# A change to a kernel

A Trainium2 kernel in raw Bass. Each change is traced through the code before it is run; then its result is given, and at the end why.

## The inputs

From the reference program:

~~~python
kernel_name = 'mk_gnn_ffn_d1_gnn_r32_bd2e38'
~~~

The reference program's inputs, by name, type and shape:

~~~text
x: float32 [3125, 256]
src: int32 [53125]
dst: int32 [53125]
L0_gnn_w: float32 [1]
L0_gnn_W1: float32 [64, 256]
L0_gnn_W2: float32 [32, 64]
L0_gnn_W3: float32 [256, 32]
L0_ffn_gamma: float32 [256]
L0_ffn_beta: float32 [256]
L0_ffn_Wr: float32 [256, 8]
L0_ffn_br: float32 [8]
L0_ffn_W1: float32 [8, 256, 512]
L0_ffn_b1: float32 [8, 512]
L0_ffn_W2: float32 [8, 512, 256]
L0_ffn_b2: float32 [8, 256]
~~~

## The kernel

This version passes the check below. Parts that the changes do not touch are left out, as marked.

~~~python
from contextlib import ExitStack
import concourse.bass as bass
from concourse import mybir
from concourse.alu_op_type import AluOpType as ALU
F32 = mybir.dt.float32
BF16 = mybir.dt.bfloat16
F16 = mybir.dt.float16
I32 = mybir.dt.int32
ACT = mybir.ActivationFunctionType
AX = mybir.AxisListType
P = 128
N = 3125
E = 53125
D = 256
T = 125
NT = N // T
G = 5
NG = NT // G
F1, F2 = 64, 32
EC = E // T
# ... lines 21 to 23 left out
CH = P
# ... lines 25 to 27 left out
NBUF = 3
NC = -(-NQ // WB)
MAX_ROUNDS = -(-E // CH)
NX = 8
DW = D + 2
H = 512
KD, KH = D // P, H // P
NB = (2 * N + NX * (P - 1)) // P
MIN_QUADS = -(-(-(-2 * N // P)) // 4)
MAX_QUADS = NB // 4
EPS = 1e-5
MAGIC = 12582912.0
HALF_RANGE = 2048
NO_EDGE = -2.0e5
BIG = 3.0e38
# ... lines 43 to 57 stand in the diff
        count_up = sb("count_up", [P, P], BF16)
        part = sb("part", [P, 1], F32)
        later = sb("later", [P, P], BF16)
        ones16 = sb("ones16", [P, P], BF16)
        ones = sb("ones", [P, P], F32)
# ... lines 63 to 65 left out
        b1_rows = sb("b1_rows", [NX * KH, P], F32)
        b1T = sb("b1T", [P, NX, KH], F32)
        gW1T = sb("gW1T", [P, KD, F1], F32)
        gW2T = sb("gW2T", [F1, F2], F32)
        gW3T = sb("gW3T", [P, D], F32)
        h2T = sb("h2T", [P, G, T], F32)
        wr_sb = sb("wr_sb", [P, KD, NX], F32)
        wr_gam = sb("wr_gam", [P, KD, NX], F32)
        br_sb = sb("br_sb", [T, NX], F32)
        br_bet = sb("br_bet", [T, NX], F32)
        gamT = sb("gamT", [P, KD], F32)
        betT = sb("betT", [P, KD], F32)
        w_sb = sb("w_sb", [P, 1], F32)
        tile1 = sb("tile1", [T, NT], F32)
        ex_m8 = sb("ex_m8", [T, NT, NX], F32)
# ... lines 81 to 86 stand in the diff
        hi_bias = sb("hi_bias", [P, 3], F32)
        rounds_f = sb("rounds_f", [1, 4], F32)
        rounds_i = sb("rounds_i", [1, 1], I32)
        psum = ctx.enter_context(nc.psum_tensor("psum", [P, 8, 512], F32))
        acc = psum[:, 0:4, :].rearrange("p b c -> p (b c)")
        L = {n: sem("load_" + n) for n in ("dst", "src", "nextrow", "small", "few", "experts")}
        x_in = [sem(f"load_x{g}") for g in range(NG)]
        c_pool, c_dve, c_pe = sem("const_pool"), sem("const_dve"), sem("const_pe")
        c_act, c_more = sem("const_act"), sem("const_more")
        link_dve, link_round, link_late = sem("link_dve"), sem("link_round"), sem("link_late")
        hi_got, kl_ready, kl_stored = sem("hi_got"), sem("kl_ready"), sem("kl_stored")
        crossing, rows_psum, rows_used = sem("crossing"), sem("rows_psum"), sem("rows_used")
        unsorted_dve, unsorted_pe = sem("unsorted_dve"), sem("unsorted_pe")
        start_dve, start_pe, size_dve, size_pe = sem("start_dve"), sem("start_pe"), sem("size_dve"), sem("size_pe")
        idx_ready, got_key = sem("idx_ready"), sem("got_key")
        rounds_ready = sem("rounds_ready")
        gW1_centred, var_ready, std_ready, rstd_ready = sem("gW1_centred"), sem("var_ready"), sem("std_ready"), sem("rstd_ready")
        xT_psum, xT_sb, z_psum, z_sb = sem("xT_psum"), sem("xT_sb"), sem("z_psum"), sem("z_sb")
        res_sum, zhi, zrest, zmid, zsplit = sem("res_sum"), sem("zhi"), sem("zrest"), sem("zmid"), sem("zsplit")
        keyT_psum, keyT_sb = sem("keyT_psum"), sem("keyT_sb")
        onehots, win_psum, win_sb = sem("onehots"), sem("win_psum"), sem("win_sb")
        at_in, applied, cts_pad = [[sem(f"at_in{i}_{k}") for k in range(2)] for i in range(NBUF)], sem("applied"), sem("cts_pad")
        y_ready, yT_psum, yT_sb = sem("y_ready"), sem("yT_psum"), sem("yT_sb")
        h2_psum, h2_sb, h3_psum = sem("h2_psum"), sem("h2_sb"), sem("h3_psum")
        tok_var, tok_std, tok_scale, tok_norm = sem("tok_var"), sem("tok_std"), sem("tok_scale"), sem("tok_norm")
        h3_used = sem("h3_used")
        res_stored, wgt_exp, wgt_ready = sem("res_stored"), sem("wgt_exp"), sem("wgt_ready")
        tok_stored, tokT_psum, tokT_sb = sem("tok_stored"), sem("tokT_psum"), sem("tokT_sb")
        wr_ready, bias_psum, logit_psum = sem("wr_ready"), sem("bias_psum"), sem("logit_psum")
        bias_sb, logit_sb = sem("bias_sb"), sem("logit_sb")
# ... lines 117 to 123 stand in the diff
        down_psum, biased, down_sb = sem("down_psum"), sem("biased"), sem("down_sb")
        w_masked, w_ready = sem("w_masked"), sem("w_ready")
        scattered = [sem(f"scattered{i}") for i in range(4)]
# ... lines 127 to 133 stand in the diff
        std = sb("std", [T, NT], F32, early)
        rstd = sb("rstd", [T, NT], F32, early)
        scale = sb("scale", [T, 2, NT], F32, early)
        xT = sb("xT", [P, 2, 3, 2 * KD * T], F32, early)
        zres = sb("zres", [T, NT, F1], F32, early)
        z3 = sb("z3", [T, NT, 3, F1], BF16, early)
# ... lines 140 to 148 stand in the diff
        one16 = sb("one16", [T, 1], F16, prep)
        begun = sb("begun", [T, NW], F16, prep)
        passed = sb("passed", [T, NW], F16, prep)
        crossed = sb("crossed", [T, NW], F16, prep)
        next_f = sb("next_f", [T, 1], F32, prep)
        hi_f = sb("hi_f", [T, EC], F32, prep)
        kl_f = sb("kl_f", [T, EC, 2], F32, prep)
        inv = sb("inv", [T, 3], F32, prep)
        pad = sb("pad", [1, 2 * CH], F32, prep)
        cnt = sb("cnt", [T, 4, NG], F32, prep)
        junk = sb("junk", [T, EC], F32, prep)
        mean_w = sb("mean_w", [F1, 2], F32, prep)
        flag = sb("flag", [P, 2], F32, prep)
        start_row = sb("start_row", [NG, T + 1], F32, prep)
        size_row = sb("size_row", [NG, T], F32, prep)
        largest_size = sb("largest_size", [NG, 1], F32, prep)
# ... lines 165 to 185 stand in the diff
        mlp = ExitStack()
        y1 = sb("y1", [T, NT, F1], F32, mlp)
        y1T = sb("y1T", [F1, G, T], F32, mlp)
        stats2 = sb("stats2", [T, NT, 6], F32, mlp)
        mv2 = sb("mv2", [T, NT, 2], F32, mlp)
# ... lines 191 to 193 left out
        tokT = sb("tokT", [P, KD, G, T], F32, mlp)
        mlp.close()
        route = ExitStack()
        rt = [sb(f"rt{i}", [T, NT, NX], F32, route) for i in range(4)]
        mask = sb("mask", [T, 2, NT, NX], F32, route)
        sel = sb("sel", [T, NT, NX], BF16, route)
        tot = sb("tot", [P, NX, NT], F32, route)
        blk = sb("blk", [P, 4, NX], F32, route)
        pos = sb("pos", [T, 2, NT], F32, route)
        pblk = sb("pblk", [T, 2, NT], F32, route)
        pblk16 = sb("pblk16", [T, 2, NT, 2], BF16, route)
        plane16 = sb("plane16", [T, 2, NT, 2], BF16, route)
        tile16 = sb("tile16", [T, NT, 2], BF16, route)
        pairno16 = sb("pairno16", [T, 2, NT, 2], BF16, route)
        oh_lane = sb("oh_lane", [T, 2, NT, P], BF16, route)
        oh_blk = sb("oh_blk", [T, 2, NT, NB], BF16, route)
        oh_val = sb("oh_val", [T, 2, 2, NT, NB], BF16, route)
        slot = sb("slot", [P, 6, NB], F32, route)
        pair_no = sb("pair_no", [T, 2], F32, route)
        spare_lane = sb("spare_lane", [T, 2, 2, NX], F32, route)
        spare_lane16 = sb("spare_lane16", [T, 2 * NX, 2], BF16, route)
        oh_spare = sb("oh_spare", [T, 2, NX, P], BF16, route)
        owns16 = sb("owns16", [T, NX, NB], BF16, route)
        spare_val = sb("spare_val", [T, 2, NX, NB], BF16, route)
# ... lines 218 to 230 stand in the diff
            def done(ins):
                st["n"] += 1
                ins.then_inc(s, 1)
            def settle():
                eng.wait_ge(s, st["base"] + st["n"])
            def start(base):
                st["base"], st["n"] = base, 0
# ... lines 238 to 241 left out
        def load_x(eng, g):
            spread(eng, res[:, g * G:(g + 1) * G, :], x_t[:, g * G:(g + 1) * G, :], x_in[g])
        PAIRS = ((0, 2), (2, 4), (4, 5))
        Z_BANK = (7, 0, 1, 2, 4)
        FILLED = [len(range(i, NT, NBUF)) for i in range(NBUF)]
# ... lines 247 to 259 left out
        tok_t = tok_dram[0:N, :].rearrange("(t p) d -> p t d", p=T)
        block = ctx.enter_context(nc.Block())
        def later_tiles(eng, body):
            with eng.Fori(0, (NT - 4) // NBUF) as i:
                for par in range(NBUF):
                    body(NBUF * i + NBUF + par, i + 1, par)
            body(NT - 1, (NT - 1) // NBUF, (NT - 1) % NBUF)
        def middle_quads(eng):
            return eng.value_load(quads_i[0:1, 0:1], min_val=MIN_QUADS - 3, max_val=MAX_QUADS - 3)
        def all_blocks(eng, middle, body):
            for b in range(8):
                body(b, b % 4, b // 4, False)
            with eng.Fori(2, middle + 2) as i:
                for j in range(4):
                    body(4 * i + j, j, i, False)
            for j in range(4):
                body(4 * (middle + 2) + j, j, middle + 2, True)
        def static(b):
            return isinstance(b, int)
        @block.sync
        def _(sp):
            edges_of = {n: v.rearrange("(p c) -> p c", c=EC) for n, v in (("dst", dst), ("src", src))}
            spread(sp, edge_i[:, 0, :], edges_of["dst"], L["dst"])
            spread(sp, edge_i[:, 1, :], edges_of["src"], L["src"])
            sp.dma_start(gW1_sb[:], gW1).then_inc(L["small"], 16)
            sp.dma_start(gW2_sb[:], gW2).then_inc(L["small"], 16)
            sp.dma_start(gW3_sb[:], gW3.rearrange("(a p) f -> p a f", p=P)).then_inc(L["small"], 16)
            sp.dma_start(b1_rows[:], b1.rearrange("e (c p) -> (e c) p", p=P)).then_inc(L["small"], 16)
            sp.dma_start(next_i[0:T - 1, :], edges_of["dst"][1:T, 0:1], allow_slow_non_contiguous=True).then_inc(L["nextrow"], 16)
            load_x(sp, 1)
            load_x(sp, 3)
            sp.wait_ge(kl_ready, 2)
            spread(sp, kl_dram[0:E, :].rearrange("(p c) k -> p (c k)", c=EC), kl_f[:].rearrange("p c k -> p (c k)"), kl_stored)
            sp.dma_start(kl_dram[E:E + CH, :].rearrange("(a c) k -> a (c k)", a=1), pad[:]).then_inc(kl_stored, 16)
            sp.dma_start(wr_sb[:], Wr.rearrange("(a p) e -> p a e", p=P)).then_inc(L["few"], 16)
            sp.dma_start(w_sb[:], gnn_w.rearrange("(a b) -> a b", a=1).broadcast_to([P, 1])).then_inc(L["few"], 16)
            for to, from_ in ((gamT, gamma), (betT, beta)):
                sp.dma_start(to[:], from_.rearrange("(k p) -> p k", p=P), allow_slow_non_contiguous=True).then_inc(L["few"], 16)
            sp.dma_start(br_sb[:], br.rearrange("(a d) -> a d", a=1).broadcast_to([T, NX])).then_inc(L["few"], 16)
            sp.wait_ge(cts_pad, 1)
            sp.wait_ge(rounds_ready, 1)
            n_rounds = sp.value_load(rounds_i[0:1, 0:1], min_val=1, max_val=MAX_ROUNDS)
            with sp.Fori(0, n_rounds) as r:
                def turn(kt, i, par, first=False):
                    sp.wait_ge(win_sb, r * NT * NC + (kt + 1) * NC)
                    sp.nop(nofuse=True)
                    sp.wait_ge(applied, SET + r * NT + (0 if first else kt - 2))
                    sp.nop(nofuse=True)
                    for half, (h0, h1) in enumerate(PARTS):
                        sp.dma_start_transpose(at[:, par, h0:h1, :], cts[:, par, h0:h1, :].rearrange(
                            "p h d -> p (h d)")).then_inc(at_in[par][half], 16)
                for kt in range(NBUF):
                    turn(kt, 0, kt, True)
                later_tiles(sp, turn)
            sp.wait_ge(got_key, (n_rounds + 1) * 16 * NG)
            sp.nop(nofuse=True)
            sp.wait_ge(y_ready, 1)
            sp.dma_start(w1_sb[:].rearrange("p e k h -> p (e k) h"),
                         W1.rearrange("e (k p) h -> p (e k) h", p=P)).then_inc(L["experts"], 16)
            sp.dma_start(w2_sb[:].rearrange("p e k h -> p (e k) h"),
                         W2.rearrange("e (k p) h -> p (e k) h", p=P)).then_inc(L["experts"], 16)
            sp.dma_start(b2_sb[:], b2.rearrange("(a e) h -> a e h", a=1).broadcast_to([P, NX, D])).then_inc(L["experts"], 16)
            for g in range(NG):
                sp.wait_ge(h3_used, (g + 1) * len(H3))
                spread(sp, out_t[:, g * G:(g + 1) * G, :], res[:, g * G:(g + 1) * G, :], res_stored)
            sp.dma_start(tok_dram[N:N + 1, :], zero_row[:]).then_inc(tok_stored, 16)
            for g in range(NG):
# ... lines 327 to 332 stand in the diff
                      allow_small_or_imprecise_dtypes=True).then_inc(c_pool, 1)
            pool.iota(part[:], pattern=[[0, 1]], base=0, channel_multiplier=1,
                      allow_small_or_imprecise_dtypes=True).then_inc(c_pool, 1)
            pool.iota(key_thr[:], pattern=[[NT * WD, NW]], base=-NT * HALF_RANGE, channel_multiplier=0,
                      allow_small_or_imprecise_dtypes=True).then_inc(c_pool, 1)
            pool.iota(dst_thr[:], pattern=[[T * WD, NG]], base=-HALF_RANGE, channel_multiplier=WD,
                      allow_small_or_imprecise_dtypes=True).then_inc(c_pool, 1)
# ... lines 340 to 344 left out
            pool.memset(eps2[:], EPS * EPS).then_inc(c_pool, 1)
            pool.memset(pad[:], NO_EDGE).then_inc(c_pool, 1)
            pool.memset(start_f[:, NG:NG + 1], float(E)).then_inc(c_pool, 1)
            pool.memset(gW3T[:], 0.0).then_inc(c_more, 1)
            pool.memset(h2T[:].rearrange("p t n -> p (t n)"), 0.0).then_inc(c_more, 1)
# ... lines 350 to 355 stand in the diff
                      allow_small_or_imprecise_dtypes=True).then_inc(c_more, 1)
            pool.iota(ex_m8[:], pattern=[[0, NT], [1, NX]], base=-NX, channel_multiplier=0,
                      allow_small_or_imprecise_dtypes=True).then_inc(c_more, 1)
            pool.iota(count_up[:], pattern=[[1, P]], base=0, channel_multiplier=0,
                      allow_small_or_imprecise_dtypes=True).then_inc(c_more, 1)
            def gather_edges():
                for g in range(NG):
                    pool.indirect_dma_start(out=gath[:, g, :, :].rearrange("p c k -> p (c k)"), out_offset=None,
                                            in_=kl_dram,
                                            in_offset=bass.IndirectOffsetOnAxis(ap=start_i[:, g:g + 1], axis=0)
# ... lines 366 to 369 left out
            pool.wait_ge(rounds_ready, 1)
            n_rounds = pool.value_load(rounds_i[0:1, 0:1], min_val=1, max_val=MAX_ROUNDS)
            with pool.Fori(0, n_rounds) as r:
                pool.wait_ge(idx_ready, r + 2)
                pool.wait_ge(keyT_psum, (r + 1) * 4)
# ... lines 375 to 424 stand in the diff
        def _(act):
            for g in (0, 2, 4):
                load_x(act, g)
            act.wait_ge(c_pool, 12)
            act.wait_ge(L["src"], 32)
            act.activation(hi_f[:], edge_i[:, 1, :], ACT.Identity, bias=hi_bias[0:T, 0:1], scale=1.0 / T).then_inc(hi_got, 1)
# ... lines 431 to 436 left out
            act.wait_ge(c_more, 2)
            act.copy(gW3T[0:F2, :], psum[0:F2, 7, 160:160 + D]).then_inc(c_act, 1)
            act.copy(b1T[:].rearrange("p e c -> p (e c)"), psum[:, 7, 416:416 + NX * KH]).then_inc(c_act, 1)
            def copy_xT(g):
                if g >= 2:
                    act.wait_ge(z_psum, g - 1)
                for i, (t0, t1) in enumerate(PAIRS):
                    n, k = (t1 - t0) * KD * T, g * len(PAIRS) + i
# ... lines 445 to 471 left out
            n_rounds = act.value_load(rounds_i[0:1, 0:1], min_val=1, max_val=MAX_ROUNDS)
            with act.Fori(0, n_rounds) as r:
# ... lines 474 to 477 left out
                def window(kt, par, c):
# ... lines 479 to 483 left out
                    act.copy(cts[:, par, :, d0:d0 + nw * WD].rearrange("p h (b d) -> p b h d", b=nb),
# ... lines 485 to 516 left out
            def copy_tokT(g):
                for t in range(G):
                    act.wait_ge(tokT_psum, g * G + t + 1)
                    act.copy(tokT[:, :, t, :], psum[:, TURN[(g * G + t) % len(TURN)], 0:KD * T].rearrange(
                        "p (k n) -> p k n", k=KD)).then_inc(tokT_sb, 1)
# ... lines 522 to 543 left out
            act.wait_ge(slots_ready, 1)
            def copy_w1(b, j):
# ... lines 546 to 548 left out
                act.copy(w1_now[:, j % 2, :, :].rearrange("p k h -> p (k h)"),
                         w1_sb[:, ds(e, 1), :, :].rearrange("p a k h -> p (a k h)")).then_inc(w1_copied, 1)
# ... lines 551 to 559 left out
            all_blocks(act, middle_quads(act), block)
        @block.tensor
        def _(pe):
# ... lines 563 to 565 left out
            for k in range(KD):
                pe.transpose(psum[:, 7, k * F1:(k + 1) * F1], gW1_sb[:, k * P:(k + 1) * P], ident[0:F1, 0:F1])
            pe.transpose(psum[0:F1, 7, 2 * F1:2 * F1 + F2], gW2_sb[:], ident[0:F2, 0:F2])
            for k in range(KD):
                last = pe.transpose(psum[0:F2, 7, 160 + k * P:160 + (k + 1) * P], gW3_sb[:, k, :], ident[:])
            last = pe.transpose(psum[:, 7, 416:416 + NX * KH], b1_rows[:], ident[0:NX * KH, 0:NX * KH])
            last.then_inc(c_pe, 1)
            def turn_x_rows(g):
                pe.wait_ge(x_in[g], 32)
                for i, (t0, t1) in enumerate(PAIRS):
# ... lines 576 to 578 left out
                    for t in range(t0, t1):
                        for k in range(KD):
                            c = ((t - t0) * KD + k) * T
                            last = pe.transpose(psum[:, 5 + n % 2, c:c + T], res[:, g * G + t, k * P:(k + 1) * P], ident[0:T, 0:T])
                    last.then_inc(xT_psum, 1)
            def first_layer(g):
                for i, (t0, t1) in enumerate(PAIRS):
                    pe.wait_ge(xT_sb, g * len(PAIRS) + i + 1)
                    for t in range(t0, t1):
                        for k in range(KD):
                            c = ((t - t0) * KD + k) * T
                            last = pe.matmul(psum[0:T, Z_BANK[g], t * F1:(t + 1) * F1], xT[:, g % 2, i, c:c + T], gW1T[:, k, :],
                                             start=(k == 0), stop=(k == KD - 1))
                last.then_inc(z_psum, 1)
            def crossing_rows():
                pe.wait_ge(crossing, 2)
                for g in range(NG):
                    grp = slice(g * T, (g + 1) * T)
                    pe.matmul(psum[0:T, g, 0:EC + 1], crossed[:, grp], dst16[:], start=True, stop=True)
                    pe.matmul(psum[0:T, g, EC + 1:EC + 2], passed[:, grp], one16[:], start=True, stop=True).then_inc(rows_psum, 1)
# ... lines 599 to 613 left out
            turn_x_rows(3)
            pe.wait_ge(size_dve, 1)
            pe.matmul(psum[0:1, 3, 0:NG], largest_size[:], ident[0:NG, 0:NG], start=True, stop=True).then_inc(size_pe, 1)
            first_layer(3)
            turn_x_rows(4)
# ... lines 619 to 625 stand in the diff
                pe.matmul(psum[:, 5, :], ones16[0:1, :], zeros16[:], start=True, stop=True).then_inc(s_, 1)
            pe.wait_ge(zsplit, NG)
            n_rounds = pe.value_load(rounds_i[0:1, 0:1], min_val=1, max_val=MAX_ROUNDS)
            with pe.Fori(0, n_rounds) as r:
                pe.wait_ge(got_key, (r + 1) * 16 * NG)
                for a in range(2):
                    for g in range(NG):
                        last = pe.transpose(psum[:, 4 + 2 * a + g // 4, (g % 4) * T:(g % 4 + 1) * T], gath[:, g, :, a],
# ... lines 634 to 637 left out
                def window(kt, par, c, early):
                    if c == 0:
                        pe.wait_ge(onehots, (r * NT + kt + 1) * 4)
                    if not early:
# ... lines 642 to 647 left out
                def apply(kt, i, par, c):
                    if c % 2 == 0:
                        pe.wait_ge(*at_count(r, i, par, c // 2))
                    for h in range(*SHARES[c]):
                        for k in range(3):
                            last = pe.matmul(acc[:, h * F1:(h + 1) * F1], at[0:T, par, h, :],
                                             z3[:, ds(kt, 1), k, :].rearrange("p a f -> p (a f)"),
# ... lines 655 to 657 left out
                for kt in range(NBUF):
# ... lines 659 to 662 left out
                def tile(kt, i, par):
                    for c in range(NC):
                        window(kt, par, c, False)
                        apply(kt - 2, i if par == 2 else i - 1, (par + 1) % NBUF, c)
                later_tiles(pe, tile)
                for kt in (NT - 2, NT - 1):
                    for c in range(NC):
                        apply(kt, kt // NBUF, kt % NBUF, c)
# ... lines 671 to 745 left out
            pe.wait_ge(slots_ready, 1)
            def turn_x(b, j, i):
                pe.wait_ge(xg_in[j], 16 * (i + 1))
# ... lines 749 to 764 left out
            def down_mm(b, j):
                e = pe.value_load(ebi[0:1, ds(b, 1)], min_val=0, max_val=NX - 1)
                pe.wait_ge(gelu_sb, b + 1)
                if not (static(b) and b < 2):
                    pe.wait_ge(down_sb, b - 1)
# ... lines 770 to 786 left out
            middle = middle_quads(pe)
# ... lines 788 to 790 left out
        def _(dve):
# ... lines 792 to 800 left out
            dve.tensor_scalar(ident[:], iota[:], part[:], None, ALU.is_equal).then_inc(c_dve, 1)
            dve.tensor_scalar(later[:], iota[:], part[:], None, ALU.is_gt).then_inc(c_dve, 1)
# ... lines 803 to 825 left out
            dve.scalar_tensor_tensor(kl_f[:, :, 0], dst16[:, 0:EC], float(NT), hi_f[:], ALU.mult, ALU.add).then_inc(kl_ready, 1)
            dve.scalar_tensor_tensor(kl_f[:, :, 1], hi_f[:], -float(T), edge_i[:, 1, :], ALU.mult, ALU.add).then_inc(kl_ready, 1)
# ... lines 828 to 844 left out
            done(dve.tensor_tensor(cnt[:, 1, :], cnt[:, 0, :], psum[0:T, 0:NG, EC], ALU.mult))
            settle()
            dve.scalar_tensor_tensor(cnt[:, 2, :], psum[0:T, 0:NG, EC + 1], float(EC), cnt[:, 1, :], ALU.mult, ALU.add).then_inc(rows_used, 1)
            scales(0)
            done(dve.tensor_tensor(junk[0:T, 0:EC - 1], dst16[:, 0:EC - 1], dst16[:, 1:EC], ALU.is_gt))
            dve.wait_ge(L["nextrow"], 16)
            done(dve.tensor_scalar(next_f[0:T - 1, :], next_i[0:T - 1, :], -float(HALF_RANGE), None, ALU.add))
            settle()
            done(dve.tensor_reduce(inv[:, 0:1], junk[0:T, 0:EC - 1], AX.X, ALU.add))
            done(dve.tensor_tensor(inv[0:T - 1, 1:2], dst16[0:T - 1, EC - 1:EC], next_f[0:T - 1, :], ALU.is_gt))
# ... lines 855 to 890 left out
            done(dve.scalar_tensor_tensor(rounds_f[:, 0:1], flag[0:1, 0:1], float(E), rounds_f[:, 1:2], ALU.mult, ALU.add))
            settle()
            floor_of(rounds_f[:, 2:3], rounds_f[:, 0:1], CH - 0.5, 1.0 / CH)
# ... lines 894 to 900 left out
            scales(4)
            for g in range(2, NG):
                rest_of_hi(g)
                rest_of_mid(g - 1)
            rest_of_mid(NG - 1)
# ... lines 906 to 912 stand in the diff
            dve.wait_ge(got_key, 16 * NG)
            for par in range(NBUF):
                last = dve.memset(cts[:, par, :, T:P], 0.0)
            last.then_inc(cts_pad, 1)
            with dve.Fori(0, n_rounds) as r:
                start(r)
                dve.wait_ge(got_key, (r + 1) * 16 * NG)
                for i, (w0, w1) in enumerate(((0, 4 * T), (4 * T, NW))):
                    dve.wait_ge(keyT_psum, r * 4 + i + 1)
                    shape = [P, w1 - w0, 2]
                    dve.tensor_tensor(keyT[:, 0, w0:w1, :], psum[:, 4 + i, 0:w1 - w0].unsqueeze(2).broadcast_to(shape),
                                      key_thr[:, w0:w1].unsqueeze(2).broadcast_to(shape), ALU.subtract).then_inc(keyT_sb, 1)
                done(dve.tensor_scalar(start_f[:, 0:NG], start_f[:, 0:NG], float(CH), float(E), ALU.add, ALU.min))
# ... lines 926 to 928 left out
                def onehot(kt, par, i):
# ... lines 930 to 932 left out
                    shape = [P, q1 - q0, n // 2, 2]
                    keys = keyT[:, a, ds(kt * NQ + q0, q1 - q0), :]
                    counts = count_up[:, 0:n].rearrange("p (n w) -> p n w", w=2)
                    dve.tensor_tensor(to[:, par, q0:q1, :].rearrange("p q (n w) -> p q n w", w=2),
                                      counts.unsqueeze(1).broadcast_to(shape), keys.unsqueeze(2).broadcast_to(shape),
# ... lines 938 to 942 left out
                for kt in range(NBUF):
# ... lines 944 to 950 left out
            for t in range(NT):
                dve.tensor_scalar(res[:, t, :], res[:, t, :], scale[:, 0, t:t + 1], scale[:, 1, t:t + 1],
# ... lines 953 to 959 left out
            def residual_group(g):
                for i in range(len(H3)):
                    dve.wait_ge(h3_psum, g * len(H3) + i + 1)
                    for t in range(2 * i, min(2 * i + 2, G)):
                        c = (t % 2) * D
                        last = dve.scalar_tensor_tensor(res[:, g * G + t, :], psum[0:T, H3[i], c:c + D], 0.0,
                                                        res[:, g * G + t, :], ALU.max, ALU.add)
                    last.then_inc(h3_used, 1)
                dve.wait_ge(h3_used, (g + 1) * len(H3))
            def moments2(g):
                for t in range(g * G, (g + 1) * G):
                    done(dve.bn_stats(stats2[:, t, :], res[:, t, :]))
# ... lines 972 to 992 left out
            def top_two(t0, t1):
                ts, n = slice(t0, t1), t1 - t0
                shape = [T, n, NX]
# ... lines 996 to 1008 left out
                dve.tensor_tensor(logit[:, ts, :], psum[0:T, 3, P + t0 * NX:P + t1 * NX].rearrange("p (t e) -> p t e", e=NX),
                                  br_bet[:].unsqueeze(1).broadcast_to(shape), ALU.add).then_inc(logit_sb, 1)
# ... lines 1011 to 1020 left out
            def weights(t0, t1):
# ... lines 1022 to 1025 left out
                done(dve.reciprocal(tok[:, ts, D], top[:, 0, ts]))
                settle()
                dve.tensor_tensor(tok[:, ts, D + 1], tok[:, ts, D], top[:, 3, ts], ALU.mult).then_inc(wgt_ready, 1)
# ... lines 1029 to 1045 left out
            done(dve.tensor_scalar(blk[:, 3, :], blk[:, 2, :], float(P), None, ALU.mult))
# ... lines 1047 to 1053 left out
            for k in range(2):
# ... lines 1055 to 1057 left out
                done(dve.tensor_scalar(pair_no[:, k:k + 1], part[0:T, :], 2.0, float(k), ALU.mult, ALU.add))
            settle()
            floor_of(pblk[:], pos[:], 0.5, 1.0 / P)
            def twice(v):
                return v.unsqueeze(len(v.shape)).broadcast_to(list(v.shape) + [2])
# ... lines 1063 to 1067 left out
            done(dve.scalar_tensor_tensor(plane16[:], twice(pblk[:]), -float(P), twice(pos[:]), ALU.mult, ALU.add))
            settle()
            for k in range(2):
# ... lines 1071 to 1077 left out
                done(dve.tensor_tensor(halves_of(oh_blk[:, k]), counts(NB), over(pblk16[:, k], NB), ALU.is_equal))
                settle()
                done(dve.tensor_tensor(halves_of(oh_val[:, k, 0]), halves_of(oh_blk[:, k]), over(tile16[:], NB), ALU.mult))
                dve.tensor_tensor(halves_of(oh_val[:, k, 1]), halves_of(oh_blk[:, k]), over(pairno16[:, k], NB),
                                  ALU.mult).then_inc(pair_oh, 1)
            done(dve.tensor_tensor(ebt[:], iota[:, 0:NB].unsqueeze(2).broadcast_to([P, NB, NX]),
                                   blk[:, 1, :].unsqueeze(1).broadcast_to([P, NB, NX]), ALU.is_ge))
            settle()
            done(dve.tensor_reduce(ebf[:], ebt[:], AX.X, ALU.add))
            floor_of(quads_f[:, 0:1], blk[0:1, 1, NX - 1:NX], 3.5, 0.25)
# ... lines 1088 to 1093 stand in the diff
            done(dve.tensor_copy(slot[:, 1, :], psum[:, 6, NB:2 * NB]))
            settle()
            floor_of(slot[:, 2, :], slot[:, 1, :], 0.5, 0.5)
            done(dve.scalar_tensor_tensor(slot[:, 3, :], slot[:, 0, :], float(T), slot[:, 2, :], ALU.mult, ALU.add))
            done(dve.tensor_scalar(slot[:, 5, :], slot[:, 0, :], 0.0, None, ALU.is_equal))
# ... lines 1099 to 1105 stand in the diff
                                   ebt[0:T, :, 1:NX].rearrange("p b e -> p e b"), ALU.subtract))
            done(dve.tensor_scalar(owns16[:, 0, :], ebt[0:T, :, 0], -1.0, 1.0, ALU.mult, ALU.add))
            settle()
            done(dve.tensor_tensor(spare_lane[:, 1], spare_lane[:, 0], tok_id[:, 0, :].unsqueeze(2).broadcast_to([T, 2, NX]),
                                   ALU.add))
# ... lines 1111 to 1114 left out
            done(dve.scalar_tensor_tensor(spare_lane16[:], sel[:, 0:2, :].rearrange("p t e -> p (t e)").unsqueeze(2).broadcast_to(
                [T, 2 * NX, 2]), float(2 * P), spare_lane[:, 1].rearrange("p t e -> p (t e)").unsqueeze(2).broadcast_to(
                [T, 2 * NX, 2]), ALU.mult, ALU.add))
            settle()
            shape = [T, 2 * NX, P // 2, 2]
            dve.tensor_tensor(oh_spare[:].rearrange("p t e (n w) -> p (t e) n w", w=2),
                              count_up[0:T, :].rearrange("p (n w) -> p n w", w=2).unsqueeze(1).broadcast_to(shape),
                              spare_lane16[:].unsqueeze(2).broadcast_to(shape), ALU.is_equal).then_inc(spare_dve, 1)
            done(dve.scalar_tensor_tensor(which[:, :, 1], slot[:, 2, :], -2.0, slot[:, 1, :], ALU.mult, ALU.add))
            done(dve.tensor_scalar(unused[:, 0, :], iota[:, 0:NB], blk[:, 1, NX - 1:NX], None, ALU.is_ge))
            done(dve.tensor_scalar(unused[:, 1, :], iota[:, 0:NB], blk[:, 1, NX - 1:NX], None, ALU.is_lt))
            done(dve.memset(first_col[:, 0:1], 1.0))
            done(dve.tensor_tensor(first_col[:, 1:NB], ebf[:, 1:NB], ebf[:, 0:NB - 1], ALU.is_gt))
            done(dve.memset(slot[:, 3, 0:1], 0.0))
# ... lines 1129 to 1136 stand in the diff
            settle()
            dve.wait_ge(spare_pe, 1)
# ... lines 1139 to 1146 stand in the diff
                if not (static(b) and b < 2):
                    dve.wait_ge(up_psum, b - 1)
                for k in range(KD):
# ... lines 1150 to 1155 stand in the diff
                dve.tensor_tensor(w_pair[:, j, :], xg[:, j, D:DW], which[:, ds(b, 1), :].rearrange("p a k -> p (a k)"),
                                  ALU.mult).then_inc(w_masked, 1)
            def row_weight(b, j):
                dve.wait_ge(w_masked, b + 1)
                dve.tensor_tensor(w_row[:, j:j + 1], w_pair[:, j, 0:1], w_pair[:, j, 1:2], ALU.add).then_inc(w_ready, 1)
            def add_b1(b, j):
                e = dve.value_load(ebi[0:1, ds(b, 1)], min_val=0, max_val=NX - 1)
                dve.wait_ge(up_psum, b + 1)
                if not (static(b) and b < 2):
                    dve.wait_ge(gelu_sb, b - 1)
                dve.tensor_tensor(up[:, j % 2, :, :], psum[:, j % 2, :].rearrange("p (c n) -> p c n", n=P),
                                  b1T[:, ds(e, 1), :].rearrange("p a c -> p (a c)").unsqueeze(2).broadcast_to([P, KH, P]),
                                  ALU.add).then_inc(up_sb, 1)
            def add_b2(b, j, i):
                e = dve.value_load(ebi[0:1, ds(b, 1)], min_val=0, max_val=NX - 1)
                dve.wait_ge(down_psum, b + 1)
                if not (static(b) and b < 4):
                    dve.wait_ge(scattered[j], 16 * i)
                dve.tensor_tensor(yb[:, j, :], psum[:, 4 + j % 2, 0:D], b2_sb[:, ds(e, 1), :].rearrange("p a h -> p (a h)"),
# ... lines 1175 to 1177 left out
                dve.tensor_scalar(yb[:, j, :], yb[:, j, :], w_row[:, j:j + 1], None, ALU.mult).then_inc(down_sb, 1)
            def expert_step(b, j, i, last):
                if not (last and j == 3):
                    copy_x(b + 1, (j + 1) % 4)
                    mask_weights(b + 1, (j + 1) % 4)
                add_b1(b, j)
                if not (last and j == 3):
# ... lines 1185 to 1196 stand in the diff
def kernel(**inputs):
    import numpy as _np
    import concourse.bacc as _bacc
    from concourse import mybir as _mybir
    from concourse.bass_utils import run_bass_kernel_spmd as _run
    nc = _bacc.Bacc("TRN2", target_bir_lowering=False, num_devices=1)
    arrays, args = {}, []
    for name in _INS:
        a = _np.ascontiguousarray(inputs[name])
        arrays[f"in_{name}_dram"] = a
        args.append(nc.dram_tensor(f"in_{name}_dram", a.shape, _mybir.dt.from_np(a.dtype), kind="ExternalInput").ap())
    for i, (shape, dtype) in enumerate(_OUTS):
        dt = _mybir.dt.from_np(_np.dtype(dtype))
        args.append(nc.dram_tensor(f"out_{i}_dram", shape, dt, kind="ExternalOutput").ap())
# ... lines 1211 to 1213 left out
~~~

## The check

Each version is built for the chip and then run in the instruction-level simulator with its race detector on. The run must end, and the outputs must be finite and agree with the reference within bounds. A version can fail by a data race, a semaphore race, a deadlock, NaN or inf, wrong values, a read of memory that it has not written, or a refusal by the build. The simulator fills memory that was never written with NaN and refuses most reads of bytes that still belong to an earlier tile. The race detector takes semaphore waits and drains, with what follows from them, as order. Queue order serves between TensorE's matmuls and transposes, except in the row-tile case below; on another engine it does not order a compute instruction's write after an earlier compute instruction's read, whatever the distance. It also counts as data races, when nothing orders them, two engines on one PSUM bank and 32-partition quadrant, reads included; two matmuls from different row tiles of one tiling mode into one bank and quadrant; and two Pool instructions in which different Q7 cores both read or both write the same 16 partitions, the cores being counted from each operand's start partition. A wait on an engine's compute instruction covers its earlier compute instructions. Most reads of SBUF or PSUM bytes last written under another tensor's name are refused, padding included.

## Change 1, to the kernel above

~~~diff
--- before.py
+++ after.py
@@ -43,15 +43,15 @@
 def build(nc, x, src, dst, gnn_w, gW1, gW2, gW3, gamma, beta, Wr, br, W1, b1, W2, b2, out):
     ctx = ExitStack()
     with ctx:
-        def sb(name, shape, dt, where=ctx):
-            return where.enter_context(nc.sbuf_tensor(name, shape, dt))
+        def sb(name, shape, dt, where=ctx, align=32):
+            return where.enter_context(nc.sbuf_tensor(name, shape, dt, align_bytes=align))
         def sem(name):
             return ctx.enter_context(nc.semaphore(name))
         def ds(start, size):
             return bass.DynSlice(start, size)
         kl_dram = nc.dram_tensor("edge_key_lo", [E + CH, 2], F32, kind="Internal").ap()
         tok_dram = nc.dram_tensor("token_rows", [N + 1, DW], F32, kind="Internal").ap()
-        res = sb("res", [T, NT, D], F32)
+        res = sb("res", [T, NT, D], F32, align=512)
         z = sb("z", [T, NT, F1], F32)
         ident = sb("ident", [P, P], F32)
         iota = sb("iota", [P, P], F32)
@@ -81,6 +81,7 @@
         logit = sb("logit", [T, NT, NX], F32)
         zero_row = sb("zero_row", [1, DW], F32)
         tok_id = sb("tok_id", [T, 2, 2], F32)
+        quads_before = sb("quads_before", [1, NB], F32)
         top = sb("top", [T, 12, NT], F32)
         key_thr = sb("key_thr", [P, NW], F32)
         dst_thr = sb("dst_thr", [T, NG], F32)
@@ -117,7 +118,7 @@
         r_dve, r_pe = sem("r_dve"), sem("r_pe")
         pair_oh, pair_mm = sem("pair_oh"), sem("pair_mm")
         spare_dve, spare_pe, sidx_ready = sem("spare_dve"), sem("spare_pe"), sem("sidx_ready")
-        slots_ready, gcol_ready, scol_ready = sem("slots_ready"), sem("gcol_ready"), sem("scol_ready")
+        slots_ready, index_ready, may_scatter = sem("slots_ready"), sem("index_ready"), sem("may_scatter")
         xg_in = [sem(f"xg_in{i}") for i in range(4)]
         xgT_psum, xgT_sb, up_psum, up_sb = sem("xgT_psum"), sem("xgT_sb"), sem("up_psum"), sem("up_sb")
         w1_copied, gelu_sb = sem("w1_copied"), sem("gelu_sb")
@@ -127,7 +128,7 @@
         early = ExitStack()
         start_f = sb("start_f", [T, NG + 1], F32, early)
         start_i = sb("start_i", [T, NG], I32, early)
-        gath = sb("gath", [T, NG, CH, 2], F32, early)
+        gath = sb("gath", [T, NG, CH, 2], F32, early, align=512)
         keyT = sb("keyT", [P, 2, NW, 2], BF16, early)
         stats = sb("stats", [T, NT, 6], F32, early)
         mv = sb("mv", [T, NT, 2], F32, early)
@@ -140,9 +141,9 @@
         gW1_sb = sb("gW1_sb", [F1, D], F32, early)
         gW2_sb = sb("gW2_sb", [F2, F1], F32, early)
         gW3_sb = sb("gW3_sb", [P, 2, F2], F32, early)
-        at = sb("at", [P, NBUF, NT, P], BF16, early)
+        at = sb("at", [P, NBUF, NT, P], BF16, early, align=512)
         prep = ExitStack()
-        edge_i = sb("edge_i", [T, 2, EC], I32, prep)
+        edge_i = sb("edge_i", [T, 2, EC], I32, prep, align=512)
         next_i = sb("next_i", [T, 1], I32, prep)
         dst16 = sb("dst16", [T, EC + 1], F16, prep)
         ends = sb("ends", [T, 2], F32, prep)
@@ -165,21 +166,20 @@
         prep.close()
         oh_col = sb("oh_col", [P, NBUF, NQ, WC2], BF16, early)
         oh_lo = sb("oh_lo", [P, NBUF, NQ, P], BF16, early)
-        cts = sb("cts", [P, NBUF, NT, P], BF16, early)
+        cts = sb("cts", [P, NBUF, NT, P], BF16, early, align=512)
         early.close()
         lt = ExitStack()
-        w1_sb = sb("w1_sb", [P, NX, KD, H], F32, lt)
-        w2_sb = sb("w2_sb", [P, NX, KH, D], F32, lt)
+        w1_sb = sb("w1_sb", [P, NX, KD, H], F32, lt, align=512)
+        w2_sb = sb("w2_sb", [P, NX, KH, D], F32, lt, align=512)
         b2_sb = sb("b2_sb", [P, NX, D], F32, lt)
-        gidx = sb("gidx", [P, NB], I32, lt)
-        sidx = sb("sidx", [P, NB], I32, lt)
+        moves = sb("moves", [P, NB + 6, 2], I32, lt)
+        landed = sb("landed", [1, NB], I32, lt)
         ebi = sb("ebi", [1, NB], I32, lt)
         quads_i = sb("quads_i", [1, 1], I32, lt)
-        tok = sb("tok", [T, NT, DW], F32, lt)
+        tok = sb("tok", [T, NT, DW], F32, lt, align=512)
         which = sb("which", [P, NB, 2], F32, lt)
-        gcol = sb("gcol", [P, 4], I32, lt)
-        scol = sb("scol", [P, 4], I32, lt)
-        xg = sb("xg", [P, 4, DW], F32, lt)
+        move = sb("move", [P, 4, 2], I32, lt)
+        xg = sb("xg", [P, 4, DW], F32, lt, align=512)
         w_pair = sb("w_pair", [P, 4, 2], F32, lt)
         w_row = sb("w_row", [P, 4], F32, lt)
         w1_now = sb("w1_now", [P, 2, KD, H], F32, lt)
@@ -218,13 +218,14 @@
         unused = sb("unused", [P, 2, NB], F32, route)
         first_col = sb("first_col", [P, NB], F32, route)
         quads_f = sb("quads_f", [1, 2], F32, route)
+        landed_f = sb("landed_f", [1, 3, NB], F32, route)
         ebt = sb("ebt", [P, NB, NX], F32, route)
         ebf = sb("ebf", [P, NB], F32, route)
         route.close()
         xgT = sb("xgT", [P, 2, KD, P], F32, lt)
         up = sb("up", [P, 2, KH, P], F32, lt)
         hT = sb("hT", [P, 2, KH, P], F32, lt)
-        yb = sb("yb", [P, 4, D], F32, lt)
+        yb = sb("yb", [P, 4, D], F32, lt, align=512)
         lt.close()
         def chain(eng, s):
             st = {"base": 0, "n": 0}
@@ -327,6 +328,17 @@
                 sp.wait_ge(tok_norm, (g + 1) * G)
                 sp.wait_ge(wgt_ready, 1 if g < NG - 1 else 2)
                 spread(sp, tok_t[:, g * G:(g + 1) * G, :], tok[:, g * G:(g + 1) * G, :], tok_stored)
+            def let_scatter(b, j, i, last):
+                if not (static(b) and b < 1):
+                    rows_of = sp.value_load(landed[0:1, ds(b, 1)], min_val=16, max_val=16 * (MAX_QUADS + 1))
+                    sp.wait_ge(scattered[(j - 1) % 4], rows_of)
+                    sp.nop(nofuse=True)
+                if not (static(b) and b < 2):
+                    sp.wait_ge(scattered[(j - 2) % 4], 16 * (i + 1 if j >= 2 else i))
+                sp.nop(nofuse=True).then_inc(may_scatter, 1)
+            sp.wait_ge(sidx_ready, 1)
+            sp.wait_ge(res_stored, 32 * NG)
+            all_blocks(sp, middle_quads(sp), let_scatter)
         @block.gpsimd
         def _(pool):
             pool.iota(iota[:], pattern=[[1, P]], base=0, channel_multiplier=0,
@@ -350,6 +362,10 @@
             pool.memset(ones16[:], 1.0).then_inc(c_more, 1)
             pool.memset(zeros16[:], 0.0).then_inc(c_more, 1)
             pool.memset(zero_row[:], 0.0).then_inc(c_more, 1)
+            pool.memset(quads_before[:, 0:1], 0.0).then_inc(c_more, 1)
+            pool.iota(quads_before[:, 1:1 + 4 * ((NB - 1) // 4)], pattern=[[16, (NB - 1) // 4], [0, 4]], base=0, channel_multiplier=0,
+                      allow_small_or_imprecise_dtypes=True).then_inc(c_more, 1)
+            pool.memset(quads_before[:, 1 + 4 * ((NB - 1) // 4):NB], 16.0 * ((NB - 1) // 4)).then_inc(c_more, 1)
             pool.iota(tok_id[:], pattern=[[1, 2], [T, 2]], base=0, channel_multiplier=1,
                       allow_small_or_imprecise_dtypes=True).then_inc(c_more, 1)
             pool.iota(tile1[:], pattern=[[1, NT]], base=1, channel_multiplier=0,
@@ -375,50 +391,32 @@
                 pool.wait_ge(applied, SET + r * NT + NT)
                 pool.nop(nofuse=True)
                 gather_edges()
-            def gather_column(b, j):
-                pool.tensor_copy(gcol[:, j:j + 1], gidx[:, ds(b, 1)]).then_inc(gcol_ready, 1)
-            def scatter_column(b, j, i):
-                if not (static(b) and b < 4):
-                    pool.wait_ge(scattered[j], 16 * i)
-                pool.tensor_copy(scol[:, j:j + 1], sidx[:, ds(b, 1)]).then_inc(scol_ready, 1)
-            def gather_block(b, j):
-                pool.wait_ge(gcol_ready, b + 1)
+            def gather_block(b, j, index):
+                pool.indirect_dma_start(out=xg[:, j, :], out_offset=None, in_=tok_dram,
+                                        in_offset=bass.IndirectOffsetOnAxis(ap=index, axis=0)
+                                        ).then_inc(xg_in[j], 16)
+            def scatter_block(b, j):
+                pool.wait_ge(down_sb, b + 1)
+                pool.wait_ge(may_scatter, b + 1)
                 pool.nop(nofuse=True)
-                pool.indirect_dma_start(out=xg[:, j, :], out_offset=None, in_=tok_dram,
-                                        in_offset=bass.IndirectOffsetOnAxis(ap=gcol[:, j:j + 1], axis=0)
-                                        ).then_inc(xg_in[j], 16)
-            def scatter_block(b, j, i):
-                pool.wait_ge(scol_ready, b + 1)
-                pool.wait_ge(down_sb, b + 1)
-                pool.nop(nofuse=True)
-                if not (static(b) and b < 1):
-                    pool.wait_ge(scattered[(j - 1) % 4], 16 * (i + 1 if j >= 1 else i))
-                pool.nop(nofuse=True)
-                pool.indirect_dma_start(out=out, out_offset=bass.IndirectOffsetOnAxis(ap=scol[:, j:j + 1], axis=0),
+                pool.indirect_dma_start(out=out, out_offset=bass.IndirectOffsetOnAxis(ap=move[:, (j + 2) % 4, 1:2], axis=0),
                                         in_=yb[:, j, :], in_offset=None, compute_op=ALU.add).then_inc(scattered[j], 16)
             def block(b, j, i, last):
-                scatters = not (static(b) and b < 2)
-                if scatters:
-                    scatter_column(b - 2, (j - 2) % 4, i if j >= 2 else i - 1)
+                pool.wait_ge(index_ready, b + 1)
+                pool.nop(nofuse=True)
                 if not last:
-                    pool.wait_ge(w_masked, b + 1)
-                    gather_column(b + 4, j)
-                    gather_block(b + 4, j)
-                if scatters:
-                    scatter_block(b - 2, (j - 2) % 4, i if j >= 2 else i - 1)
+                    gather_block(b + 4, j, move[:, j, 0:1])
+                if not (static(b) and b < 2):
+                    scatter_block(b - 2, (j - 2) % 4)
             pool.wait_ge(slots_ready, 1)
             pool.wait_ge(tok_stored, 32 * NG + 16)
             for j in range(4):
-                gather_column(j, j)
-            for j in range(4):
-                gather_block(j, j)
-            pool.wait_ge(sidx_ready, 1)
-            pool.wait_ge(res_stored, 32 * NG)
+                gather_block(j, j, moves[:, j, 0:1])
             middle = middle_quads(pool)
             all_blocks(pool, middle, block)
             for j in (2, 3):
-                scatter_column(4 * (middle + 2) + j, j, middle + 2)
-                scatter_block(4 * (middle + 2) + j, j, middle + 2)
+                pool.wait_ge(index_ready, 4 * (middle + 2) + j + 3)
+                scatter_block(4 * (middle + 2) + j, j)
             for j in range(4):
                 pool.wait_ge(scattered[j], 16 * (middle + 3))
         @block.scalar
@@ -619,7 +617,7 @@
             first_layer(4)
             pe.wait_ge(zhi, NG)
             pe.wait_ge(rounds_ready, 1)
-            pe.wait_ge(c_more, 9)
+            pe.wait_ge(c_more, 12)
             for b in range(4):
                 pe.matmul(psum[:, b, :], ones16[0:1, :], zeros16[:], start=True, stop=True).then_inc(applied, 1)
             for s_ in (applied, win_psum):
@@ -906,7 +904,7 @@
             done(dve.tensor_scalar(scale[:, 0, :], rstd[:], 1.0, None, ALU.add))
             done(dve.scalar_tensor_tensor(scale[:, 1, :], mv[:, :, 0], -1.0, rstd[:], ALU.mult, ALU.mult))
             settle()
-            dve.wait_ge(c_more, 9)
+            dve.wait_ge(c_more, 12)
             dve.wait_ge(rounds_ready, 1)
             n_rounds = dve.value_load(rounds_i[0:1, 0:1], min_val=1, max_val=MAX_ROUNDS)
             done, settle, start, st = chain(dve, link_round)
@@ -1088,6 +1086,9 @@
             done(dve.tensor_scalar(quads_i[:], quads_f[:, 0:1], -3.0, None, ALU.add))
             settle()
             done(dve.tensor_scalar(ebi[:], ebf[0:1, :], float(NX - 1), None, ALU.min))
+            done(dve.memset(moves[:, NB:NB + 6, 0], 0))
+            done(dve.memset(moves[:, 0:6, 1], 0))
+            done(dve.memset(landed_f[:, 0, :], 1.0))
             settle()
             dve.wait_ge(pair_mm, 2)
             done(dve.tensor_copy(slot[:, 0, :], psum[:, 6, 0:NB]))
@@ -1099,7 +1100,7 @@
             settle()
             done(dve.tensor_scalar(slot[:, 4, :], slot[:, 3, :], -float(T), None, ALU.add))
             settle()
-            dve.scalar_tensor_tensor(gidx[:], slot[:, 5, :], float(N + T), slot[:, 4, :], ALU.mult, ALU.add).then_inc(slots_ready, 1)
+            dve.scalar_tensor_tensor(moves[:, 0:NB, 0], slot[:, 5, :], float(N + T), slot[:, 4, :], ALU.mult, ALU.add).then_inc(slots_ready, 1)
             done(dve.tensor_tensor(spare_lane[:, 0], tot[0:T, :, NT - 1].unsqueeze(1).broadcast_to([T, 2, NX]), rt[2][:, 0:2, :],
                                    ALU.subtract))
             done(dve.tensor_tensor(owns16[:, 1:NX, :], ebt[0:T, :, 0:NX - 1].rearrange("p b e -> p e b"),
@@ -1129,8 +1130,9 @@
             settle()
             done(dve.tensor_scalar(which[:, :, 0], which[:, :, 1], -1.0, 1.0, ALU.mult, ALU.add))
             done(dve.tensor_tensor(slot[:, 3, 1:NB], slot[:, 4, 0:NB - 1], unused[:, 1, 1:NB], ALU.mult))
+            done(dve.tensor_tensor(landed_f[:, 0, 0:NB - 1], first_col[0:1, 0:NB - 1], first_col[0:1, 1:NB], ALU.max))
+            settle()
             done(dve.tensor_tensor(first_col[:], first_col[:], unused[:, 1, :], ALU.mult))
-            settle()
             done(dve.scalar_tensor_tensor(slot[:, 0, :], unused[:, 0, :], part[:], slot[:, 3, :], ALU.mult, ALU.add))
             settle()
             done(dve.scalar_tensor_tensor(slot[:, 1, :], first_col[:], -float(2 * N), slot[:, 0, :], ALU.mult, ALU.add))
@@ -1139,8 +1141,14 @@
             done(dve.scalar_tensor_tensor(slot[:, 0, :], psum[:, 2, 0:NB], -1.0, slot[:, 1, :], ALU.add, ALU.max))
             settle()
             done(dve.tensor_tensor(slot[:, 3, :], slot[:, 0, :], slot[:, 5, :], ALU.mult))
-            settle()
-            dve.scalar_tensor_tensor(sidx[:], slot[:, 4, :], 0.0, slot[:, 3, :], ALU.max, ALU.add).then_inc(sidx_ready, 1)
+            done(dve.tensor_tensor(landed_f[:, 1, :], landed_f[:, 0, :], unused[0:1, 0, :], ALU.max))
+            settle()
+            done(dve.scalar_tensor_tensor(landed_f[:, 2, :], landed_f[:, 1, :], 16.0, quads_before[:], ALU.mult, ALU.add))
+            settle()
+            done(dve.tensor_scalar(landed[:], landed_f[:, 2, :], 16.0, None, ALU.max))
+            settle()
+            dve.scalar_tensor_tensor(moves[:, 6:NB + 6, 1], slot[:, 4, :], 0.0, slot[:, 3, :], ALU.max, ALU.add).then_inc(sidx_ready, 1)
+            dve.wait_ge(sidx_ready, 1)
             dve.wait_ge(L["experts"], 48)
             def copy_x(b, j):
                 dve.wait_ge(xgT_psum, b + 1)
@@ -1150,6 +1158,8 @@
                     last = dve.tensor_scalar(xgT[:, j % 2, k, :], psum[:, 6 + j % 2, k * P:(k + 1) * P], gamT[:, k:k + 1],
                                              betT[:, k:k + 1], ALU.mult, ALU.add)
                 last.then_inc(xgT_sb, 1)
+            def next_moves(b, j):
+                dve.tensor_copy(move[:, j, :], moves[:, ds(b + 4, 1), :].rearrange("p a k -> p (a k)")).then_inc(index_ready, 1)
             def mask_weights(b, j):
                 if not (static(b) and b < 4):
                     dve.wait_ge(down_sb, b - 3)
@@ -1185,12 +1195,15 @@
                     row_weight(b + 1, (j + 1) % 4)
                 if not (static(b) and b < 1):
                     add_b2(b - 1, (j - 1) % 4, i if j >= 1 else i - 1)
+                next_moves(b + 1, (j + 1) % 4)
             copy_x(0, 0)
             mask_weights(0, 0)
             row_weight(0, 0)
+            next_moves(0, 0)
             middle = middle_quads(dve)
             all_blocks(dve, middle, expert_step)
             add_b2(4 * (middle + 2) + 3, 3, middle + 2)
+            next_moves(4 * (middle + 3) + 1, 1)
 _INS = ['x', 'src', 'dst', 'L0_gnn_w', 'L0_gnn_W1', 'L0_gnn_W2', 'L0_gnn_W3', 'L0_ffn_gamma', 'L0_ffn_beta',
         'L0_ffn_Wr', 'L0_ffn_br', 'L0_ffn_W1', 'L0_ffn_b1', 'L0_ffn_W2', 'L0_ffn_b2']
 _OUTS = [((N, D), 'float32')]
~~~

### Trace

1. The hunks in order.
- `sb` gains `align=32`; `res`, `gath`, `at`, `edge_i`, `cts`, `w1_sb`, `w2_sb`, `tok`, `xg`, `yb` get 512.
- New `quads_before` [1, NB].
- `gcol_ready`, `scol_ready` become `index_ready`, `may_scatter`.
- `gidx`, `sidx`, `gcol`, `scol` become `moves` [P, NB+6, 2], `landed`, `move` [P, 4, 2]; `landed_f` joins `route`.
- SP gains `let_scatter`.
- Pool writes `quads_before` (three more `c_more`); its index copies and its waits on `w_masked`, `scattered`, `sidx_ready`, `res_stored` leave the block loop.
- PE and DVE `c_more` waits go 9 to 12.
- DVE fills `moves`, `landed_f`, `landed`; one `settle()` moves above the `first_col` multiply; `next_moves` is added.

2. Constants. NB = (6250 + 1016)//128 = 56; MIN_QUADS 13, MAX_QUADS 14; B = 4·(middle+3) is 52 or 56 blocks. The SBUF total cannot be formed, since NW, NQ, WC2 are left out. Alignment adds under 512 bytes for each of ten tensors; `moves` is 496 bytes against 448 for the two it replaces.

3. `c_more` and `quads_before`. Old increments: gW3T, h2T, ones16, zeros16, zero_row, tok_id, tile1, ex_m8, count_up = 9; three more give 12, the full count. `act.wait_ge(c_more, 2)` still means the first two. The iota writes columns 1..52 with 16·((b−1)//4), the memset columns 53..55 with 208; column 0 is 0. The ranges are disjoint and the DVE read follows its wait for 12.

4. `moves`. Writes: column 0 rows 56..61 (memset), rows 0..55 (`slots_ready`); column 1 rows 0..5 (memset), rows 6..61 (`sidx_ready`). All 62×2 elements are written, none twice. `next_moves(b)` reads row b+4, so it carries the gather index of block b+4 and the scatter index of block b−2. Calls: b=0, then b+1 up to B, then B+1; the last row is 56+5 = 61, in bounds. `dve.wait_ge(sidx_ready, 1)` orders these reads after the writes. Pool's first four gathers read `moves[:, j, 0:1]` after `slots_ready`; the later DVE write touches only column 1, other bytes.

5. `index_ready`. `next_moves(n)` brings it to n+1; total B+2. Pool block b waits b+1, gathers with `move[:, b%4, 0]` and scatters block b−2 with slot ((b−2)+2)%4 = b%4, the right slot. Tail: blocks B−2, B−1 wait B+1 and B+2, and use slots 0 and 1, as `next_moves(B)` and `next_moves(B+1, 1)` wrote them.

6. Is `move` overwritten while a DMA still reads it? `next_moves(b+1)` replaces the slot of `next_moves(b−3)`, read by the gather of block b+1 and the scatter of block b−5. Gather: `copy_x(b+1)` waits `xgT_psum >= b+2`, behind PE's `xg_in` wait. Scatter: `add_b2(b−1)` just before waits `scattered[j] >= 16*i`, which is block b−5 complete; b=5 waits `scattered[0] >= 16`, and for b<5 no scatter read the slot. In the last step `copy_x` is skipped, but the last quad issues no gathers. The final call follows `add_b2(B−1)`, which waits for block B−5, the reader of slot 1.

7. Is `xg` overwritten early now that `pool.wait_ge(w_masked, b + 1)` is gone? The gather of b+4 waits `index_ready >= b+1`. `next_moves(b)` is issued after `copy_x(b)` and `mask_weights(b)`; the wait covers the earlier DVE instructions, and `copy_x(b)` had waited for PE's reads of `xg`. Both readers are ordered before the gather.

8. The moved `settle()`. After it come `first_col *= unused[:, 1]` and the write of `slot[:, 0]`, then a `settle()` before `first_col` is read. The max into `landed_f[:, 0, 0:55]` reads `first_col` before the new `settle()`, which orders that read ahead of the multiply. Column 55 keeps the memset 1.0. `which[:, :, 1]` read `slot[:, 1]` several settles before it is rewritten. The `landed_f` chain has a settle at each link. `landed` is written before the instruction that increments `sidx_ready`, which SP waits for.

9. The value of `landed[b]`. It is max(16, 16·((b−1)//4) + 16·flag), flag = first_col[b] or first_col[b+1] or unused[b]. Block b−1 complete means `scattered[(b−1)%4] = 16·((b−1)//4 + 1)`. Flag 1 waits for block b−1; flag 0 waits for block b−5 only; for b=1..4 the max forces 16, block b−1. The largest value is 224, under the declared 240. Block b−2 is always awaited: b=2 `scattered[0] >= 16`, b=4 `scattered[2] >= 16`, b=5 `scattered[3] >= 16`. So with flag 0 the accumulating scatters of b−1 and b are in flight together.

10. Do those two name a common row of `out`? Flag 0 means block b is neither the first nor the last of its expert, so b−1 has the same expert. A token reaches one expert once, so real rows differ. Both blocks are full unless b−1 is partial, and only an expert's last block holds padding, where flag is set for it (first_col[b+1]) and for its follower (first_col[b]). An expert of one block has both flags. Unused blocks carry flag 1. Blocks b and b−3: b waited for b−2, whose issue followed `may_scatter`, which waited for b−4 and, only under a flag, b−3; block b−1's permission waited for b−3, and SP passes that wait before granting b. So everything up to b−2 is complete. The position computation is in lines left out. Whether the detector tracks an indirect scatter by the rows named or by all of `out`, the Trainium skill does not say; by rows, there is no overlap.

11. Are the waits ambiguous? Per `scattered[j]` one DMA is in flight: block b+4 needs `down_sb`, after `add_b2` waited for block b. With flag 0 SP waits for 16·((b−1)//4) on a semaphore that block b−1 later raises, but b−5's completion was already observed when b−3 was granted. `sp.nop(...).then_inc(may_scatter, 1)` signals only waits already passed, no data of SP, so the Trainium skill's warning in "PSUM — Partial Sum Buffer" about increments on a trailing nop does not bite. `res_stored >= 160` now reaches the scatters through `may_scatter`.

12. Deadlock? Pool block b needs `next_moves(b)`, in DVE step b−1, needing `up_psum b` (gather b−1, Pool block b−5), scatter b−6 (block b−4). Scatter b−2 needs `down_sb >= b−1` from `add_b2(b−2)` in the same step, and `may_scatter >= b−1`, needing scatters b−3, b−4, issued in earlier blocks. Every dependency points backward. The final waits 16·(middle+3) match B/4 scatters per semaphore. Lines 1185 onward show the step order; `down_mm` scheduling is left out.

13. Legality. The index operands are one-element strided views of int32 at static addresses; the int32 memsets and the fp32-to-int32 write into SBUF start 4-byte aligned; the new two-input DVE operations all start at partition 0. A register-valued wait on SP already appears as `r * NT * NC + ...`.

14. Weighing. No certain fault was found. The riskiest access is the scatter of block b overlapping that of b−1, kept apart where rows can meet by `sp.wait_ge(scattered[(j - 1) % 4], rows_of)`. Next come space under alignment and the changed aliasing of stacked tensors. The forecast is a pass, with a data race on `out` the likeliest alternative.

Verdict before the run: it passes the check (chance of passing: 62 in 100).

### Result

The version passed the check. It also gave the right result on a Trainium2 chip.

## Why change 1 passed

A near version failed with a data race:

~~~text
RaceCondition: Single-core race (core 0)
WRITE(first_col) without proper synchronization with prior op READ(first_col) which is DVE instruction #442, but this WRITE is only synchronized with DVE instructions through #439.
Prior Instruction I-4916 : DVE TensorTensor out=[dt.float32@landed_f_set:[[168, 1], [1, 55]]] in=[dt.float32@first_col_set:[[56, 1], [1, 55]], dt.float32@first_col_set+1:[[56, 1], [1, 55]]] op=AluOpType.max  update:S[link_late]++1
Current Instruction I-4917 : DVE TensorTensor out=[dt.float32@first_col_set:[[56, 128], [1, 56]]] in=[dt.float32@first_col_set:[[56, 128], [1, 56]], dt.float32@unused_set+56:[[112, 128], [1, 56]]] op=AluOpType.mult  update:S[link_late]++1
~~~

From that version to this one:

~~~diff
--- before.py
+++ after.py
@@ -1132,6 +1132,6 @@
             done(dve.tensor_tensor(slot[:, 3, 1:NB], slot[:, 4, 0:NB - 1], unused[:, 1, 1:NB], ALU.mult))
             done(dve.tensor_tensor(landed_f[:, 0, 0:NB - 1], first_col[0:1, 0:NB - 1], first_col[0:1, 1:NB], ALU.max))
+            settle()
             done(dve.tensor_tensor(first_col[:], first_col[:], unused[:, 1, :], ALU.mult))
-            settle()
             done(dve.scalar_tensor_tensor(slot[:, 0, :], unused[:, 0, :], part[:], slot[:, 3, :], ALU.mult, ALU.add))
             settle()
~~~

The tightest spot is `first_col` on DVE. The change adds a read, the `ALU.max` of `first_col[0:1, 0:NB - 1]` and `first_col[0:1, 1:NB]` into `landed_f[:, 0, 0:NB - 1]`, just ahead of `dve.tensor_tensor(first_col[:], first_col[:], unused[:, 1, :], ALU.mult)`, which overwrites those bytes in place.

The deciding rule comes from the check's description: off TensorE, queue order does not order a compute instruction's write after an earlier compute instruction's read. The `settle()` between the two lines waits until every `done` of the chain is counted, the max included.

The near version had that `settle()` after the multiply. The message names the pair: I-4916, the max over 55 columns (NB − 1, NB = 56), is DVE instruction #442, and the write I-4917 was synchronized only through #439. The three uncovered instructions match the `which[:, :, 0]` write, the `slot[:, 3, 1:NB]` write and the max. In the kernel before the change the multiply stood before that `settle()` safely: no read of `first_col` preceded it, and an earlier `settle()` covered its writers.

The Trainium skill, "VectorE: DVE Perf Modes", measures stale same-engine reads after writes; it gives no measurement for a write after a read. The near version on a chip: not run. This version was right on a chip.

The trace in hindsight. The forecast was right. Step 8 decided it: the max reads `first_col` before the moved `settle()`, the order whose absence the near version's message reports.

Step 12 leaves out one dependency. `add_b1(b−1)` waits `up_psum >= b`, which needs "gather b−1, Pool block b−5" as the step says, but step b−1 also runs `copy_x(b)`, which needs block b's gather, from Pool block b−4. `add_b2(b−2)` waits for block b−2−4; "scatter b−6 (block b−4)" is correct. All dependencies still point backward. Step 1 says that Pool's waits on `sidx_ready` and `res_stored` leave the block loop; they stood before that loop, and SP now makes them.

Steps 7 and 10 rested on left-out lines (the `xgT_psum` increment, the position computation). The pass settles SBUF space, aliasing after alignment, and the detector's acceptance of overlapping scatters for these inputs.

To carry over. When a change adds a read of a buffer just before an in-place update on the same non-TensorE engine, check that a semaphore wait or an explicit drain covering the read stands between the two, and move the existing wait up if it sits below the update and another wait still stands before the updated buffer is read.
